# Extra matmuls on the tensor engine during the first group's row-maxima phase, replacing the idle-matmul hook

A Trainium2 kernel in raw Bass, reviewed for correctness before it was run.

## The reference

~~~python
import numpy as np
import jax
import jax.numpy as jnp
def _softmax(x, axis=-1):
    return jax.nn.softmax(x, axis=axis)
def _gelu(x):
    return jax.nn.gelu(x, approximate=True)
def _silu(x):
    return jax.nn.silu(x)
def _sigmoid(x):
    return jax.nn.sigmoid(x)
def _layernorm(x, axis=-1, eps=1e-05):
    m = jnp.mean(x, axis=axis, keepdims=True)
    v = jnp.var(x, axis=axis, keepdims=True)
    return (x - m) / jnp.sqrt(v + eps)
def _scatter_add(tgt, idx, src, axis=0):
    return tgt.at[idx].add(src)
def _segment_sum(src, seg, n):
    return jax.ops.segment_sum(src, seg, n)
kernel_name = 'mk_decoder_postln_d1_seqx_r8_f3f241'
def setup_inputs(seed: int=0):
    np.random.seed(seed)
    _w = jnp.asarray
    def _rec_inputs():
        import jax
        import jax.numpy as jnp
        _rk = jax.random.key(seed)
        x = 0.0001212 + 1 * jax.random.normal(jax.random.fold_in(_rk, 1), (4, 256, 256), jnp.float32)
        _lenS = 256 - jax.random.randint(jax.random.fold_in(_rk, 7), (4,), 0, max(1, 256 // 4) + 1, jnp.int32)
        _lenS2 = 256 - jax.random.randint(jax.random.fold_in(_rk, 8), (4,), 0, max(1, 256 // 4) + 1, jnp.int32)
        _ctx_2048P = jax.random.normal(jax.random.fold_in(_rk, 11), (4, 16, 256), jnp.float32)
        _ctx_2048c = jax.random.dirichlet(jax.random.fold_in(_rk, 511), 0.3 * jnp.ones((16,), jnp.float32), (4, 256))
        _ctx_2048t = jnp.einsum('bsk,bkd->bsd', _ctx_2048c, _ctx_2048P)
        _ctx_2048t = _ctx_2048t * jax.lax.rsqrt(jnp.mean(jnp.square(_ctx_2048t)) + 1e-12) * 0.953939
        ctx_2048 = 0.000173663 + 1.0001 * (_ctx_2048t + 0.3 * jax.random.normal(jax.random.fold_in(_rk, 611), (4, 256, 256), jnp.float32))
        return (x, ctx_2048)
    x, ctx_2048 = _rec_inputs()
    def _L0_attn_setup():
        import jax, jax.numpy as jnp
        import numpy as np
        D_MODEL = 256
        N_HEADS = 32
        N_KV_HEADS = 8
        D_K = D_MODEL // N_HEADS
        REPS = N_HEADS // N_KV_HEADS
        B, S = (2, 256)
        key = jax.random.key(seed)
        ks = jax.random.split(key, 6)
        sd = 1.0 / np.sqrt(D_MODEL)
        return {'x': jax.random.normal(ks[0], (B, S, D_MODEL), jnp.float32), 'Wq': jax.random.normal(ks[1], (D_MODEL, N_HEADS * D_K), jnp.float32) * sd, 'bq': jnp.zeros((N_HEADS * D_K,), jnp.float32), 'Wk': jax.random.normal(ks[2], (D_MODEL, N_KV_HEADS * D_K), jnp.float32) * sd, 'bk': jnp.zeros((N_KV_HEADS * D_K,), jnp.float32), 'Wv': jax.random.normal(ks[3], (D_MODEL, N_KV_HEADS * D_K), jnp.float32) * sd, 'bv': jnp.zeros((N_KV_HEADS * D_K,), jnp.float32), 'Wo': jax.random.normal(ks[4], (N_HEADS * D_K, D_MODEL), jnp.float32) * sd, 'bo': jnp.zeros((D_MODEL,), jnp.float32)}
    _L0_attn_all = _L0_attn_setup()
    _L0_attn_in = {k: v for k, v in _L0_attn_all.items() if k in ('Wq', 'bq', 'Wk', 'bk', 'Wv', 'bv', 'Wo', 'bo')}
    del _L0_attn_all
    def _L0_xattn_setup():
        import jax, jax.numpy as jnp
        import numpy as np
        B_DIM, T_DIM, C_DIM = (16, 128, 256)
        def _wkv(w, u, k, v):
            Bn, Tn, Cn = k.shape
            NEG_INF = jnp.float32(-1e+38)
            def step(carry, kv_t):
                p, q, o = carry
                kt, vt = kv_t
                no = jnp.maximum(o, u + kt)
                A = jnp.exp(o - no)
                E = jnp.exp(u + kt - no)
                y = (A * p + E * vt) / (A * q + E)
                no2 = jnp.maximum(w + o, kt)
                A2 = jnp.exp(w + o - no2)
                E2 = jnp.exp(kt - no2)
                return ((A2 * p + E2 * vt, A2 * q + E2, no2), y)
            init = (jnp.zeros((Bn, Cn), k.dtype), jnp.zeros((Bn, Cn), k.dtype), jnp.full((Bn, Cn), NEG_INF, k.dtype))
            kT = jnp.moveaxis(k, 1, 0)
            vT = jnp.moveaxis(v, 1, 0)
            _, yT = jax.lax.scan(step, init, (kT, vT))
            return jnp.moveaxis(yT, 0, 1)
        key = jax.random.key(seed)
        k1, k2, k3, k4 = jax.random.split(key, 4)
        w = -jnp.exp(jax.random.normal(k1, (C_DIM,), jnp.float32))
        u = jax.random.normal(k2, (C_DIM,), jnp.float32)
        k = jax.random.normal(k3, (B_DIM, T_DIM, C_DIM), jnp.float32)
        v = jax.random.normal(k4, (B_DIM, T_DIM, C_DIM), jnp.float32)
        return {'B': B_DIM, 'T': T_DIM, 'C': C_DIM, 'w': w, 'u': u, 'k': k, 'v': v}
    _L0_xattn_all = _L0_xattn_setup()
    _L0_xattn_in = {k: v for k, v in _L0_xattn_all.items() if k in ('w', 'u')}
    del _L0_xattn_all
    def _L0_ffn_setup():
        import jax, jax.numpy as jnp
        import numpy as np
        HID = 256
        INTER = 1024
        NEXP = 8
        TOPK = 2
        EPS = 1e-05
        def _mock_fused_moe(x, selected_experts, routing_weights, expert_weight):
            y = jnp.einsum('bsh,hd->bsd', x, expert_weight)
            scale = routing_weights.sum(axis=-1, keepdims=True)
            return y * scale
        key = jax.random.key(seed)
        ks = jax.random.split(key, 6)
        s = lambda fan_in: 1.0 / np.sqrt(fan_in)
        return {'hidden_states': jax.random.normal(ks[0], (4, 512, HID), dtype=jnp.float32), 'gate_w': jax.random.uniform(ks[1], (HID, NEXP), jnp.float32, -s(HID), s(HID)), 'up_w': jax.random.uniform(ks[2], (HID, INTER), jnp.float32, -s(HID), s(HID)), 'down_w': jax.random.uniform(ks[3], (INTER, HID), jnp.float32, -s(INTER), s(INTER)), 'expert_weight': jax.random.normal(ks[4], (HID, HID), dtype=jnp.float32), 'ln_gamma': jnp.ones((HID,), jnp.float32), 'ln_beta': jnp.zeros((HID,), jnp.float32)}
    _L0_ffn_all = _L0_ffn_setup()
    _L0_ffn_in = {k: v for k, v in _L0_ffn_all.items() if k in ('gate_w', 'up_w', 'down_w', 'expert_weight', 'ln_gamma', 'ln_beta')}
    del _L0_ffn_all
    return {'x': x, 'ctx_2048': ctx_2048, 'L0_attn_Wq': _L0_attn_in['Wq'], 'L0_attn_bq': _L0_attn_in['bq'], 'L0_attn_Wk': _L0_attn_in['Wk'], 'L0_attn_bk': _L0_attn_in['bk'], 'L0_attn_Wv': _L0_attn_in['Wv'], 'L0_attn_bv': _L0_attn_in['bv'], 'L0_attn_Wo': _L0_attn_in['Wo'], 'L0_attn_bo': _L0_attn_in['bo'], 'L0_xattn_w': _L0_xattn_in['w'], 'L0_xattn_u': _L0_xattn_in['u'], 'L0_ffn_gate_w': _L0_ffn_in['gate_w'], 'L0_ffn_up_w': _L0_ffn_in['up_w'], 'L0_ffn_down_w': _L0_ffn_in['down_w'], 'L0_ffn_expert_weight': _L0_ffn_in['expert_weight'], 'L0_ffn_ln_gamma': _L0_ffn_in['ln_gamma'], 'L0_ffn_ln_beta': _L0_ffn_in['ln_beta']}
def reference(x, ctx_2048, L0_attn_Wq, L0_attn_bq, L0_attn_Wk, L0_attn_bk, L0_attn_Wv, L0_attn_bv, L0_attn_Wo, L0_attn_bo, L0_xattn_w, L0_xattn_u, L0_ffn_gate_w, L0_ffn_up_w, L0_ffn_down_w, L0_ffn_expert_weight, L0_ffn_ln_gamma, L0_ffn_ln_beta):
    import jax
    import jax.numpy as jnp
    def _L0_attn_ref(x, Wq, bq, Wk, bk, Wv, bv, Wo, bo):
        import jax, jax.numpy as jnp
        import numpy as np
        D_MODEL = 256
        N_HEADS = 32
        N_KV_HEADS = 8
        D_K = D_MODEL // N_HEADS
        REPS = N_HEADS // N_KV_HEADS
        B, S = (2, 256)
        b, s, _ = x.shape
        Q = (x @ Wq + bq).reshape(b, s, N_HEADS, D_K).transpose(0, 2, 1, 3)
        K = (x @ Wk + bk).reshape(b, s, N_KV_HEADS, D_K).transpose(0, 2, 1, 3)
        V = (x @ Wv + bv).reshape(b, s, N_KV_HEADS, D_K).transpose(0, 2, 1, 3)
        K = jnp.repeat(K, REPS, axis=1)
        V = jnp.repeat(V, REPS, axis=1)
        scores = jnp.einsum('bhqd,bhkd->bhqk', Q, K) / jnp.sqrt(jnp.float32(D_K))
        attn = jax.nn.softmax(scores, axis=-1)
        out = jnp.einsum('bhqk,bhkd->bhqd', attn, V)
        out = out.transpose(0, 2, 1, 3).reshape(b, s, N_HEADS * D_K)
        return out @ Wo + bo
    def _L0_xattn_ref(B, T, C, w, u, k, v):
        import jax, jax.numpy as jnp
        import numpy as np
        B_DIM, T_DIM, C_DIM = (16, 128, 256)
        def _wkv(w, u, k, v):
            Bn, Tn, Cn = k.shape
            NEG_INF = jnp.float32(-1e+38)
            def step(carry, kv_t):
                p, q, o = carry
                kt, vt = kv_t
                no = jnp.maximum(o, u + kt)
                A = jnp.exp(o - no)
                E = jnp.exp(u + kt - no)
                y = (A * p + E * vt) / (A * q + E)
                no2 = jnp.maximum(w + o, kt)
                A2 = jnp.exp(w + o - no2)
                E2 = jnp.exp(kt - no2)
                return ((A2 * p + E2 * vt, A2 * q + E2, no2), y)
            init = (jnp.zeros((Bn, Cn), k.dtype), jnp.zeros((Bn, Cn), k.dtype), jnp.full((Bn, Cn), NEG_INF, k.dtype))
            kT = jnp.moveaxis(k, 1, 0)
            vT = jnp.moveaxis(v, 1, 0)
            _, yT = jax.lax.scan(step, init, (kT, vT))
            return jnp.moveaxis(yT, 0, 1)
        return _wkv(w, u, k, v)
    def _L0_ffn_ref(hidden_states, gate_w, up_w, down_w, expert_weight, ln_gamma, ln_beta):
        import jax, jax.numpy as jnp
        import numpy as np
        HID = 256
        INTER = 1024
        NEXP = 8
        TOPK = 2
        EPS = 1e-05
        def _mock_fused_moe(x, selected_experts, routing_weights, expert_weight):
            y = jnp.einsum('bsh,hd->bsd', x, expert_weight)
            scale = routing_weights.sum(axis=-1, keepdims=True)
            return y * scale
        residuals = hidden_states
        logits = jnp.einsum('bsh,he->bse', hidden_states, gate_w)
        routing_weights, selected_experts = jax.lax.top_k(logits, TOPK)
        h = jnp.einsum('bsh,hi->bsi', residuals, up_w)
        h = jnp.square(jax.nn.relu(h))
        shared_out = jnp.einsum('bsi,ih->bsh', h, down_w)
        moe_out = _mock_fused_moe(hidden_states, selected_experts, routing_weights, expert_weight)
        y = shared_out + moe_out
        mu = y.mean(axis=-1, keepdims=True)
        var = jnp.mean(jnp.square(y - mu), axis=-1, keepdims=True)
        return (y - mu) * jax.lax.rsqrt(var + EPS) * ln_gamma + ln_beta
    x = _layernorm(x + _L0_attn_ref(x, L0_attn_Wq, L0_attn_bq, L0_attn_Wk, L0_attn_bk, L0_attn_Wv, L0_attn_bv, L0_attn_Wo, L0_attn_bo), axis=-1)
    x = _layernorm(x + _L0_xattn_ref(4, 256, 256, L0_xattn_w, L0_xattn_u, x, ctx_2048), axis=-1)
    x = _layernorm(x + _L0_ffn_ref(x, L0_ffn_gate_w, L0_ffn_up_w, L0_ffn_down_w, L0_ffn_expert_weight, L0_ffn_ln_gamma, L0_ffn_ln_beta), axis=-1)
    return x
_drawn_inputs = setup_inputs
def setup_inputs(seed=0):
    import zlib
    import numpy as np
    out = dict(_drawn_inputs(seed))
    spreads = {'L0_attn_bq': (0.0, 0.679),
     'L0_attn_bk': (0.0, 0.8),
     'L0_attn_bv': (0.0, 0.1),
     'L0_attn_bo': (0.0, 0.1),
     'L0_ffn_ln_gamma': (1.0, 0.2),
     'L0_ffn_ln_beta': (0.0, 0.1)}
    factors = {}
    for name, (base, spread) in spreads.items():
        noise = np.random.default_rng([zlib.crc32(name.encode()), seed]).standard_normal(out[name].shape)
        drawn = base * np.exp(spread * noise) if base else spread * noise
        out[name] = jnp.asarray(drawn.astype(out[name].dtype))
    for name, factor in factors.items():
        out[name] = (out[name] * factor).astype(out[name].dtype)
    return out
~~~

## The kernel before

This version passed the check below.

Parts that the change does not touch are left out, as marked.

~~~python
import concourse.bass as bass
from concourse import mybir
from contextlib import ExitStack
import numpy as np
def decoder_layer(nc, x, x_cols, ctx_cols, w_qk, w_post, up_w, down_w, out):
    fp32, bf16 = mybir.dt.float32, mybir.dt.bfloat16
    ALU = mybir.AluOpType
    ACT = mybir.ActivationFunctionType
    AX = mybir.AxisListType.X
    B, T, D = out.shape
    P = 128
    TT = T // P
    CT = D // P
    HD = 8
    KVD = 64
    NG = KVD // HD
    REP = D // KVD
    GS = 4
    NSET = NG // GS
    HS = GS * REP
    PARTS = 3
    HT = 2
    HALF = P // HT
    HH = HS // HT
    JH = GS // HT
    BLOCKS = [(0, 0), (0, 1), (1, 0), (0, 2), (1, 1), (2, 0)]
    SCALE = float(np.float32(1.0) / np.sqrt(np.float32(HD)))
    NI = 8
    NE = 8
    EPS = 1e-5
    NEG = -1e38
    ONE_PAIR = 1.0 + 2.0 ** -9 - 2.0 ** -16
    UNITS = 16
    PERIOD = TT * UNITS
    GROUPS = TT * B
    CHUNKS = [(b, (h,)) for b in range(B) for h in range(TT)]
    NC = len(CHUNKS)
    WIDE = sum(b < B - 1 for b, tiles in CHUNKS)
    PAIRING = 15
    AT = {
# ... lines 41 to 125 left out
        "xbo": (228, 229, 531, 532, 671, 909, 980, 1061),
        "att": (243, 424, 541, 588, 742, 946, 1067, 1193),
        "att_e": (244, 425, 542, 594, 743, 947, 1068, 1200),
        "op": (259, 439, 555, 622, 756, 964, 1079, 1202),
        "h1": (267, 440, 567, 627, 759, 969, 1102, 1203),
        "st0": (280, 463, 605, 628, 760, 971, 1106, 1204),
        "var0": (287, 474, 623, 642, 773, 978, 1107, 1205),
        "pow0": (288, 475, 638, 643, 800, 979, 1108, 1216),
        "nor0": (302, 487, 649, 663, 801, 995, 1116, 1217),
        "x1": (318, 499, 650, 692, 818, 1013, 1121, 1218),
        "x1_e": (319, 500, 659, 711, 819, 1023, 1127, 1220),
        "top0": (327, 513, 661, 718, 847, 1033, 1128, 1225),
        "top1": (343, 518, 660, 722, 836, 1044, 1134, 1226),
        "del0": (351, 534, 662, 725, 852, 1035, 1135, 1227),
        "del1": (352, 533, 667, 739, 863, 1045, 1137, 1228),
        "re0": (360, 535, 677, 747, 898, 1046, 1147, 1235),
        "re2": (368, 558, 672, 748, 873, 1047, 1155, 1247),
        "re3": (377, 543, 700, 763, 864, 1048, 1154, 1248),
        "re1": (400, 540, 683, 740, 865, 1050, 1141, 1231),
        "ex0": (404, 546, 693, 772, 903, 1065, 1163, 1236),
        "den0": (405, 564, 704, 798, 919, 1085, 1165, 1245),
        "den1": (406, 570, 705, 799, 920, 1089, 1166, 1246),
        "nv0": (407, 574, 694, 796, 928, 1084, 1164, 1244),
        "ex1": (417, 559, 707, 807, 932, 1074, 1169, 1249),
        "yd0": (418, 580, 714, 808, 933, 1090, 1172, 1254),
        "num0": (421, 601, 749, 811, 931, 1114, 1170, 1251),
        "yd1": (426, 581, 728, 849, 975, 1097, 1179, 1262),
        "nv1": (431, 617, 786, 856, 1007, 1091, 1184, 1250),
        "num1": (435, 606, 750, 812, 953, 1115, 1171, 1255),
        "yn0": (436, 618, 780, 826, 954, 1117, 1185, 1257),
        "ln": (442, 602, 729, 850, 976, 1098, 1180, 1266),
        "rx": (443, 603, 730, 853, 1014, 1105, 1191, 1267),
        "unit": (453, 621, 731, 862, 1015, 1119, 1194, 1275),
        "yn1": (454, 634, 787, 857, 1008, 1118, 1186, 1259),
        "raw": (455, 635, 788, 870, 1016, 1143, 1192, 1274),
        "y": (480, 636, 789, 872, 1030, 1144, 1195, 1276),
        "yt": (483, 645, 790, 875, 1036, 1152, 1207, 1285),
        "h2": (485, 646, 804, 888, 1053, 1153, 1208, 1286),
        "st1": (486, 647, 805, 889, 1054, 1160, 1209, 1287),
        "var1": (501, 655, 806, 890, 1055, 1161, 1210, 1288),
        "pow1": (502, 658, 815, 891, 1082, 1167, 1223, 1289),
        "nor1": (511, 669, 828, 900, 1083, 1168, 1224, 1290),
        "x2": (512, 676, 833, 917, 1103, 1175, 1229, 1298),
        "x2_e": (515, 684, 843, 918, 1104, 1176, 1230, 1300),
        "expert0": (527, -1, 1019, -1, 1125, -1, 1292, -1),
        "tp0": (552, -1, 1020, -1, 1126, -1, 1310, -1),
        "eo0": (553, -1, 1028, -1, 1132, -1, 1311, -1),
        "x2b": (554, 670, 1148, 1196, 1232, 1233, 1234, 1297),
        "up0": (572, 723, 897, 934, 1156, 1182, 1268, 1306),
        "up1": (573, 738, 914, 949, 1157, 1199, 1269, 1307),
        "re_0": (579, 744, 916, 950, 1158, 1201, 1270, 1317),
        "sq0": (585, 779, 939, 951, 1187, 1212, 1271, 1321),
        "up2": (591, 761, 846, 965, 1173, 1222, 1242, 1308),
        "up3": (592, 771, 859, 966, 1177, 1238, 1243, 1319),
        "re_1": (612, 791, 869, 985, 1178, 1241, 1261, 1325),
        "sq1": (644, 817, 940, 1094, 1211, 1260, 1294, 1326),
        "down0_0": (648, -1, 1037, -1, 1206, -1, 1293, -1),
        "down0_1": (673, -1, 1038, -1, 1213, -1, 1295, -1),
        "down0_2": (674, -1, 1063, -1, 1214, -1, 1296, -1),
        "down0_3": (675, -1, 1064, -1, 1215, -1, 1299, -1),
        "h3": (687, 845, 1077, 1120, 1221, 1284, 1312, 1340),
        "expert1": (-1, 688, -1, 992, -1, 1252, -1, 1301),
        "st2": (689, 866, 1086, 1123, 1263, 1291, 1313, 1341),
        "tp1": (-1, 709, -1, 993, -1, 1253, -1, 1323),
        "eo1": (-1, 721, -1, 1018, -1, 1256, -1, 1324),
        "down1_0": (-1, 792, -1, 1078, -1, 1272, -1, 1322),
        "down1_1": (-1, 822, -1, 1092, -1, 1279, -1, 1328),
        "down1_2": (-1, 823, -1, 1109, -1, 1280, -1, 1329),
        "down1_3": (-1, 835, -1, 1110, -1, 1281, -1, 1336),
        "var2": (868, 899, 1087, 1124, 1264, 1309, 1314, 1342),
        "pow2": (896, 952, 1088, 1133, 1265, 1315, 1320, 1343),
        "nor2": (912, 973, 1093, 1197, 1277, 1316, -1, -1),
        "h4": (927, 1056, 1151, 1198, 1278, 1318, 1333, 1345),
        "st3": (977, 1057, 1188, 1237, 1302, 1330, 1334, 1346),
        "var3": (984, 1058, 1189, 1239, 1303, 1331, 1335, 1347),
        "pow3": (1039, 1059, 1190, 1240, 1304, 1332, 1338, 1348),
        "nor3": (1040, 1066, 1219, 1282, 1305, 1337, 1339, 1350),
        "store": (1049, 1258, 1273, 1283, 1327, 1344, 1349, 1351),
    }
    WARM = 8
    TICKS = range(max(max(v) for v in AT.values()) + 1)
    SQ_POOL = ()
    LOAD_AFTER = (0, 0, 0, 0, 0, 12, 24, 0, 0, 40, 0, 0, 0, 0)
    PARCELS = ((0,), (1,))
    NP = len(PARCELS)
    SCORE_MAX, SCORE_EXP, MAX_OF, EXP_OF = ({tick: n for n, tick in enumerate(AT[name])}
                                            for name in ("score_max", "score_exp", "max", "exp"))
    def before(p, batches=1):
        return max([q + 1 for q in range(p) if CHUNKS[q][0] <= CHUNKS[p][0] - batches
                    and set(CHUNKS[q][1]) & set(CHUNKS[p][1])], default=0)
    def chunk_of(b, tile):
        return next(p for p, (batch, tiles) in enumerate(CHUNKS) if batch == b and tile in tiles)
    def columns_of(p):
        tiles = CHUNKS[p][1]
        return slice(tiles[0] * P, (tiles[-1] + 1) * P)
    def width(p):
        return P * len(CHUNKS[p][1])
    def up_count(p):
        return NI * width(p) // (2 * T)
    DOWN_PARTS = 4
    ectx = ExitStack()
    with ectx:
        def sb(name, shape, dt=fp32):
            return ectx.enter_context(nc.sbuf_tensor(name, shape, dt))
        def ps(name, shape, dt=fp32):
            return ectx.enter_context(nc.psum_tensor(name, shape, dt))
        def sem(name):
            return ectx.enter_context(nc.semaphore(name))
        def flat(ap):
            return ap.rearrange("p a b -> p (a b)")
        qk_sb = sb("qk_sb", [P, w_qk.shape[1]])
        post_sb = sb("post_sb", [P, w_post.shape[1]])
        up_sb = sb("up_sb", [P, CT, NI * P])
        down_sb = sb("down_sb", [P, NI, D])
        def columns(packed, at, n):
            return packed[:, at:at + n]
        KV_COLS = CT * 2 * KVD + NSET + 1
        wkv_cols = columns(qk_sb, 0, CT * 2 * KVD).rearrange("p (c n) -> p c n", c=CT)
        wq_cols = columns(qk_sb, KV_COLS, CT * D).rearrange("p (c n) -> p c n", c=CT)
        bq_sb = columns(qk_sb, CT * 2 * KVD, NSET)
        bkv_sb = columns(qk_sb, CT * 2 * KVD + NSET, 1)
        wo_sb = columns(post_sb, 0, CT * D).rearrange("p (c n) -> p c n", c=CT)
        expert_sb = columns(post_sb, CT * D, CT * (D + NE)).rearrange("p (c n) -> p c n", c=CT)
        VECS = CT * (2 * D + NE)
        bo_sb = columns(post_sb, VECS, D)
        gamma_sb = columns(post_sb, VECS + D, D)
        beta_sb = columns(post_sb, VECS + 2 * D, D)
        decay_sb = columns(post_sb, VECS + 3 * D, CT)
        bonus_sb = columns(post_sb, VECS + 3 * D + CT, CT)
        ident = sb("ident", [P, P])
        ident_bf = sb("ident_bf", [P, P], bf16)
        minus_half = sb("minus_half", [P, TT])
        x_in = [sb(f"x_in{b}", [P, TT, D]) for b in range(B)]
        x_t = [sb(f"x_t{b}", [P, CT, T]) for b in range(B)]
        ctx_t = [sb(f"ctx_t{b}", [P, CT, T]) for b in range(B)]
        q_parts = [sb(f"q_parts{i}", [P, PARTS, NSET, T], bf16) for i in range(2)]
        k_parts = [sb(f"k_parts{i}", [KVD, PARTS, T], bf16) for i in range(2)]
        kv_rest = [sb(f"kv_rest{i}", [2 * KVD, T]) for i in range(2)]
        k_rest, v_t = [kv[0:KVD] for kv in kv_rest], [kv[KVD:2 * KVD] for kv in kv_rest]
        q_rows = [sb(f"q_rows{b}", [P, NSET, HH, T], bf16) for b in range(B)]
        k_rows = [sb(f"k_rows{b}", [P, NSET * JH, T], bf16) for b in range(B)]
        sel_q = flat(up_sb[:, :, :]).bitcast(bf16)[:, 0:PARTS * P * HD].rearrange("p (a x i r) -> p a x i r", a=PARTS, x=HH, r=HD)
        sel_k = flat(down_sb[:, :, :]).bitcast(bf16)[0:KVD, 0:PARTS * KVD * HD] \
            .rearrange("p (a x i r) -> p a x i r", a=PARTS, x=NSET * JH, r=HD)
        one_row = sb("one_row", [P, 1])
        v_cols = [sb(f"v_cols{b}", [P, TT * NSET, GS * 32 + HS]) for b in range(B)]
        maxima = [sb(f"maxima{i}", [P, NSET, HT, HD, HH]) for i in range(2)]
        maxima_hi = [m[:].rearrange("p g u a h -> p (g u a h)").bitcast(bf16)
                     .rearrange("p (g u a h z) -> p g u a h z", g=NSET, u=HT, a=HD, z=2)[:, :, :, :, :, 1]
                     for m in maxima]
        max_t = sb("max_t", [P, NSET, P], bf16)
        probs = [sb(f"probs{i}", [P, REP * P]) for i in range(8)]
        heads_t = [sb(f"heads_t{i}", [P, REP * P]) for i in range(2)]
        inv_sum = sb("inv_sum", [P, NSET, REP * GS])
        att = sb("att", [P, TT, CT, P])
        att_t = sb("att_t", [P, CT, T])
        h1 = sb("h1", [P, TT, D])
        x1 = [sb(f"x1_{i}", [P, TT, D]) for i in range(2)]
        x1_t = sb("x1_t", [P, CT, T])
        bonus_decay = sb("bonus_decay", [P, 2, CT])
        delta = sb("delta", [P, CT, T])
# ... lines 287 to 314 left out
        ps_max = [ps(f"ps_max{i}", [P, 2, T]) for i in range(2)]
        ps_exp = [ps(f"ps_exp{i}", [P, REP * P]) for i in range(2)]
        ps_heads = [ps(f"ps_heads{i}", [P, REP * P]) for i in range(2)]
        ps_a = ps("ps_a", [P, 2 * T])
        ps_b = ps("ps_b", [P, 2 * T])
# ... lines 320 to 344 left out
        s_sel_zero, s_sel_q, s_sel_k, s_one_row = sem("s_sel_zero"), sem("s_sel_q"), sem("s_sel_k"), sem("s_one_row")
        s_ksel, s_krow0, s_qsel, s_qrow0 = sem("s_ksel"), sem("s_krow0"), sem("s_qsel"), sem("s_qrow0")
        s_krows = [sem(f"s_krows{b}") for b in range(B)]
        s_max_mm = sem("s_max_mm")
# ... lines 349 to 389 left out
        A_BY = in_order([(name, b) for name in ("k", "q0", "q1", "v") for b in range(B)
# ... lines 391 to 393 left out
        A_USE = {use: i for i, use in enumerate(A_BY)}
# ... lines 395 to 402 left out
        def first_step(use):
            name, p = use
            return (f"up{2 * int(name[1])}" if name[0] == "u" else f"{name}_0" if name[0] == "d" else name), p
        ffn_banks = [ps_b[:, :], flat(ps_max[0][:, :, :]), flat(ps_max[1][:, :, :]), ps_exp[0][:, :], ps_exp[1][:, :],
                     ps_heads[0][:, :]]
        def ffn_bank(name, p):
# ... lines 409 to 413 left out
        FFN_USES = [(name, p) for p in range(NC)
                    for name in [f"expert{i}" for i in CHUNKS[p][1]] + [f"u{u}" for u in range(up_count(p))]
                    + [f"down{i}" for i in CHUNKS[p][1]]]
        FFN_USE = {}
# ... lines 418 to 448 left out
        def q_row_copies(engine, b, g, qp, among=range(PARTS)):
            for r, block in enumerate(BLOCKS):
                if block[0] == qp and block[1] in among:
                    engine.dma_start(row_block(q_rows[b][:, g], r), q_parts[b % 2][:, qp, g, :]) \
                        .then_inc(s_rows[b][g], 16)
        def k_row_copies(engine, b, kp):
            for r, block in enumerate(BLOCKS):
                if block[1] == kp:
                    engine.dma_start(row_block(k_rows[b][:, :, :], r), k_parts[b % 2][:, kp, :]) \
                        .then_inc(s_krows[b], 16)
        def rows_of_part(side, part):
# ... lines 460 to 471 left out
        SEL_COPIES = sum(len([r for r in runs(rows_of_part(0, part)) if r]) for part in range(PARTS))
        k_banks = [ps_b, ps_exp[1]]
        q_banks = [ps_exp[0], ps_heads[0], ps_b, ps_exp[1]]
        def q_bank(b, g):
            return ps_heads[g][:, 0:T] if b == 0 else ps_a[:, 0:T]
        block = ectx.enter_context(nc.Block())
        @block.sync
        def _(sp):
# ... lines 480 to 493 left out
            for tick in TICKS:
# ... lines 495 to 512 left out
                for s in range(GROUPS):
                    b, h = s // TT, s % TT
                    for n, sets in enumerate(PARCELS):
                        if AT[f"mc{n}"][s] == tick:
                            a_done(sp, (f"m{n}", s))
                            for g in sets:
                                sp.dma_start(row_block(q_rows[b][:, g, :, h * P:h * P + P], len(BLOCKS)),
                                             max_t[:, g, :]).then_inc(s_mrows[s % 3][g], 16)
                for p, (b, tiles) in enumerate(CHUNKS):
                    if AT["store"][p] == tick:
                        chunk_done(sp, s_out, p)
                        if len(tiles) == TT:
                            sp.dma_start(out[b].rearrange("(t p) c -> p t c", p=P), y_out[:]).then_inc(s_store[tiles[0]], 16)
                        else:
                            i = tiles[0]
                            sp.dma_start(out[b, i * P:i * P + P, :], y_out[:, i, :]).then_inc(s_store[tiles[0]], 16)
            for i in range(TT):
                sp.wait_ge(s_store[i], 16 * stores(NC, i))
        @block.tensor
        def _(pe):
            def open_a(use):
                if A_USE[use] >= 1:
                    a_done(pe, A_BY[A_USE[use] - 1])
            def open_ffn(name, p):
                k, n = ffn_bank(name, p), FFN_USE[name, p]
                if n >= 1:
                    pe.wait_ge(s_ffn_read[k], n)
                elif k in (1, 2):
                    pe.wait_ge(s_max, UNITS * GROUPS)
                elif k in (3, 4):
                    pe.wait_ge(s_exp, UNITS * GROUPS)
                elif k == 5:
                    pe.wait_ge(s_att, GROUPS - 1)
            def transposes(src, p):
                n = width(p)
                for c in range(CT):
                    for k, i in enumerate(CHUNKS[p][1]):
                        last = nc.tensor.transpose(ps_a[:, c * n + k * P:c * n + k * P + P],
                                                   src[:, i, c * P:c * P + P], ident[:, :])
                last.then_inc(s_a, 1)
            def maxima_unit(s, i):
                n, b, h = UNITS * s + i, s // TT, s % TT
                g, j, half = maxima_of(i)
                at, jj = HALF * (j // JH), j % JH
                if b == 0:
                    if h == 0 and i % 8 == 0:
                        pe.wait_ge(s_krow0, g + 1)
                    if h == 0 and g == 0:
                        pe.wait_ge(s_qrow0, 2 * jj + half + 1)
                elif h == 0 and i == 0:
                    pe.wait_ge(s_krows[b], 16 * len(BLOCKS))
                if h == 0 and i % 8 == 0 and (b >= 1 or g >= 1):
                    pe.wait_ge(s_rows[b][g], 16 * len(BLOCKS))
                if n >= 2:
                    pe.wait_ge(s_max, n - 1)
                for r in range(2):
                    last = nc.tensor.matmul(ps_max[n % 2][:, r, :],
                                            q_rows[b][at:at + HALF, g, REP * jj + 2 * half + r, h * P:h * P + P],
                                            k_rows[b][at:at + HALF, JH * g + jj, :], start=True, stop=True)
                last.then_inc(s_max_mm, 1)
            def exp_unit(s, i):
                n, b, h = UNITS * s + i, s // TT, s % TT
                g, kt, j = i // 8, (i // 4) % 2, i % 4
                at, jj = HALF * (j // JH), j % JH
                if i % 8 == 0:
                    pe.wait_ge(s_mrows[s % 3][g], 16 * (s // 3 + 1))
                if n >= 2:
                    pe.wait_ge(s_exp, n - 1)
                nc.tensor.matmul(ps_exp[n % 2][:, :], k_rows[b][at:at + HALF, JH * g + jj, kt * P:kt * P + P],
                                 q_rows[b][at:at + HALF, g, REP * jj:REP * jj + REP, h * P:h * P + P],
                                 start=True, stop=True).then_inc(s_exp_mm, 1)
            def pv_group(s, i):
                n, b = 4 * s + i, s // TT
                g, kt = i // 2, i % 2
                if s % TT == 0 and i == 0:
                    a_done(pe, ("v", b))
                pe.wait_ge(s_exp, 4 * n + 4)
                if i == 0 and s < 2:
                    pe.wait_ge(s_qrest[s], 1)
                if i == 0 and s >= 2:
                    pe.wait_ge(s_att, s - 1)
                for j in range(GS):
                    at = (NSET * kt + g) * (GS * 32 + HS) + 32 * j - HS * g
                    last = nc.tensor.matmul(ps_heads[s % 2][32 * j:32 * j + 32, :], flat(v_cols[b][:, :, :])[:, at:at + 32],
                                            probs[(4 * n + j) % 8][:, :], start=(i == 0), stop=(i == 2 * NSET - 1))
                last.then_inc(s_pv, 1)
            def idle_matmul(src):
                nc.tensor.matmul(ps_exp[0][:, :], src[:, 0:P], src[:, 0:P].rearrange("p (a t) -> p a t", a=1)
                                 .broadcast_to([P, REP, P]), start=True, stop=True)
            pe.wait_ge(s_warm, 1)
            for i in range(WARM):
                idle_matmul(flat(max_t[:, :, :]))
            pe.wait_ge(s_ident, 2)
            for tick in TICKS:
                n = SCORE_EXP.get(tick)
                if n is not None:
                    exp_unit(n // UNITS, n % UNITS)
                n = SCORE_MAX.get(tick)
                if n is not None:
                    maxima_unit(n // UNITS, n % UNITS)
                for kp, done in enumerate((s_k1, s_k2, s_k3)):
                    if AT["ksel"][kp] == tick:
                        pe.wait_ge(done, 1)
                        if kp == 0:
                            pe.wait_ge(s_sel_k, SEL_COPIES)
                        for x in range(NSET * JH):
                            ins = nc.tensor.matmul(k_banks[x // 2][:, x % 2 * T:x % 2 * T + T],
                                                   sel_k[:, kp, x].rearrange("p i r -> p (i r)"), k_parts[0][:, kp, :],
                                                   start=(kp == 0 and x % 2 == 0),
                                                   stop=(kp == PARTS - 1 and x % 2 == 1))
                            if kp == PARTS - 1 and x % 2 == 1:
                                ins.then_inc(s_ksel, 1)
                for x, bank in enumerate(q_banks):
                    for qp, done in enumerate((s_q1, s_q2, s_q3)):
                        if AT[f"qsel{x}"][qp] == tick:
                            pe.wait_ge(done[0], 1)
                            if x == 0 and qp == 0:
                                pe.wait_ge(s_sel_q, SEL_COPIES)
                            if x == 1 and qp == 0:
                                pe.wait_ge(s_qrest[0], 1)
                            if x >= 2 and qp == 0:
                                pe.wait_ge(s_krow0, x - 1)
                            for y in range(2):
                                ins = nc.tensor.matmul(bank[:, y * T:y * T + T], sel_q[:, qp, 2 * x + y].rearrange("p i r -> p (i r)"),
                                                       q_parts[0][:, qp, 0, :],
                                                       start=(qp == 0 and y == 0), stop=(qp == PARTS - 1 and y == 1))
                            if qp == PARTS - 1:
                                ins.then_inc(s_qsel, 1)
                if tick in AT.get("idle", ()):
                    idle_matmul(ident_bf)
                for b in range(B):
                    if AT["k"][b] == tick:
                        if b == 0:
                            pe.wait_ge(s_wkv, 16)
                        open_a(("k", b))
                        pe.wait_ge(s_xt[b], 16)
                        for c in range(CT):
                            last = nc.tensor.matmul(ps_a[:, 0:T], wkv_cols[:, c, :], x_t[b][:, c, :],
                                                    start=(c == 0), stop=(c == CT - 1))
                        last.then_inc(s_a, 1)
                    for g in range(NSET):
                        if AT[f"q{g}"][b] == tick:
                            if b == 0:
                                pe.wait_ge(s_wq, 16)
                            else:
                                open_a((f"q{g}", b))
                            pe.wait_ge(s_xt[b], 16)
                            for c in range(CT):
                                last = nc.tensor.matmul(q_bank(b, g), wq_cols[:, c, g * P:g * P + P],
                                                        x_t[b][:, c, :], start=(c == 0), stop=(c == CT - 1))
                            last.then_inc(s_q0 if b == 0 else s_a, 1)
                    if AT["v"][b] == tick:
                        open_a(("v", b))
                        a_done(pe, ("k", b))
                        for i in range(TT):
                            last = nc.tensor.transpose(ps_a[:, i * KVD:i * KVD + KVD], v_t[b % 2][:, i * P:i * P + P],
                                                       ident[KVD:P, KVD:P])
                        last.then_inc(s_a, 1)
                for s in range(GROUPS):
                    for n, sets in enumerate(PARCELS):
                        if AT[f"m{n}"][s] == tick:
                            open_a((f"m{n}", s))
                            pe.wait_ge(s_mparts[n], s + 1)
                            for g in sets:
                                last = nc.tensor.transpose(ps_a_bf[:, g * P:g * P + P],
                                                           maxima_hi[s % 2][:, g].rearrange("p u a h -> p (u a h)"),
                                                           ident_bf[:, :])
                            last.then_inc(s_a, 1)
                    for i in range(2 * NSET):
                        if AT[f"pv{i}"][s] == tick:
                            pv_group(s, i)
                    if AT["ht"][s] == tick:
                        pe.wait_ge(s_heads, s + 1)
                        for r in range(REP):
                            last = nc.tensor.transpose(ps_heads[s % 2][:, r * P:r * P + P],
                                                       heads_t[s % 2][:, r * P:r * P + P], ident[:, :])
                        last.then_inc(s_headst, 1)
                for p, (b, tiles) in enumerate(CHUNKS):
                    n = width(p)
                    if AT["att"][p] == tick:
                        open_a(("att", p))
                        pe.wait_ge(s_att, TT * b + tiles[-1] + 1)
                        for c in range(CT):
                            for k, i in enumerate(tiles):
                                last = nc.tensor.transpose(ps_a[:, c * n + k * P:c * n + k * P + P], att[:, i, c, :],
                                                           ident[:, :])
                        last.then_inc(s_a, 1)
                    if AT["op"][p] == tick:
                        if p == 0:
                            pe.wait_ge(s_w_post, 16)
                        open_a(("op", p))
                        a_done(pe, ("att", p))
                        for k, i in enumerate(tiles):
                            for c in range(CT):
                                last = nc.tensor.matmul(ps_a[:, k * D:k * D + D], att_t[:, c, i * P:i * P + P],
                                                        wo_sb[:, c, :], start=(c == 0), stop=(c == CT - 1))
                        last.then_inc(s_a, 1)
                    if AT["x1"][p] == tick:
                        open_a(("x1", p))
                        chunk_done(pe, s_x1, p)
                        transposes(x1[b % 2], p)
                    if AT["yt"][p] == tick:
                        open_a(("yt", p))
                        pe.wait_ge(s_y, p + 1)
                        for k, i in enumerate(tiles):
                            for c in range(CT):
                                last = nc.tensor.transpose(ps_a[:, k * D + c * P:k * D + c * P + P],
                                                           y_t[:, c, i * P:i * P + P], ident[:, :])
                        last.then_inc(s_a, 1)
                    if AT["x2"][p] == tick:
# ... lines 723 to 725 left out
                    for i in tiles:
                        if AT[f"expert{i}"][p] == tick:
# ... lines 728 to 730 left out
                            for c in range(CT):
                                last = nc.tensor.matmul(ffn_banks[k][:, 0:D + NE], x2_t[:, c, i * P:i * P + P],
                                                        expert_sb[:, c, :], start=(c == 0), stop=(c == CT - 1))
                            last.then_inc(s_ffn[k], 1)
                    per_bank = NI // up_count(p)
                    for u in range(up_count(p)):
                        for half in range(2):
# ... lines 738 to 745 left out
                            for v in range(half * per_bank // 2, (half + 1) * per_bank // 2):
                                m = per_bank * u + v
                                for c in range(CT):
                                    last = nc.tensor.matmul(ffn_banks[k][:, v * n:v * n + n],
                                                            up_sb[:, c, m * P:m * P + P], x2_t[:, c, columns_of(p)],
                                                            start=(c == 0), stop=(c == CT - 1))
                            if half == 1:
                                last.then_inc(s_ffn[k], 1)
                    for i in tiles:
                        for part in range(DOWN_PARTS):
# ... lines 756 to 762 left out
                            for m in range(part * ms, (part + 1) * ms):
                                if i == tiles[0] and m % per_bank == 0:
                                    pe.wait_ge(s_inner, ups_before(p) + m // per_bank + 1)
                                last = nc.tensor.matmul(down_part(p, i), inner_t[:, m, i * P:i * P + P],
                                                        down_sb[:, m, :], start=(m == 0), stop=(m == NI - 1))
                            if part == DOWN_PARTS - 1:
                                last.then_inc(s_ffn[ffn_bank(f"down{i}", p)], 1)
        @block.scalar
        def _(act):
# ... lines 772 to 788 left out
            for tick in TICKS:
                n = EXP_OF.get(tick)
                if n is not None:
                    act.wait_ge(s_exp_mm, n + 1)
                    if n >= 8:
                        act.wait_ge(s_pv, (n - 8) // 4 + 1)
                    nc.scalar.activation(probs[n % 8][:, :], ps_exp[n % 2][:, :], ACT.Exp,
                                         scale=SCALE).then_inc(s_exp, 1)
                for x in range(2):
                    if AT["kev"][x] == tick:
                        act.wait_ge(s_ksel, x + 1)
                        act.wait_ge(s_one_row, 1)
                        nc.scalar.activation(flat(k_rows[0][:, 2 * x:2 * x + 2, :]), k_banks[x][:, :],
                                             ACT.Identity, bias=one_row[:, 0:1]).then_inc(s_krow0, 1)
                for x in range(4):
                    if AT["qev"][x] == tick:
                        act.wait_ge(s_qsel, x + 1)
                        nc.scalar.activation(flat(q_rows[0][:, 0, 2 * x:2 * x + 2, :]), q_banks[x][:, :],
                                             ACT.Copy).then_inc(s_qrow0, 1)
                for b in range(B):
                    if AT["kv"][b] == tick:
# ... lines 810 to 944 left out
        def _(gp):
# ... lines 946 to 953 left out
            gp.wait_ge(s_ident, 1)
            gp.tensor_copy(ident_bf[:], ident[:]).then_inc(s_ident, 1)
            for i in range(2):
                gp.memset(maxima[i][:, :, :, PARTS:HD], 0.0).then_inc(s_zeros, 1)
# ... lines 958 to 965 left out
            for tick in TICKS:
                for b in range(1, B):
                    if AT["clear_k"][b] == tick:
                        gp.memset(flat(k_rows[b][:, :, :]).bitcast(fp32), ONE_PAIR).then_inc(s_ones, 1)
                    if AT["clear_q"][b] == tick:
                        gp.memset(q_rows[b][:].rearrange("p g h t -> p (g h t)").bitcast(fp32), 0.0).then_inc(s_ones, 1)
                    if AT["clear_v"][b] == tick:
                        own(gp.memset(v_cols[b][:], 0.0))
# ... lines 974 to 1111 left out
        def _(dve):
# ... lines 1113 to 1148 left out
            nc.vector.tensor_reduce(one_row[:, :], ident[:, :].rearrange("p (i r) -> p r i", r=HD)[:, len(BLOCKS):len(BLOCKS) + 1, :],
                                    AX, ALU.max).then_inc(s_one_row, 1)
            nc.vector.memset(q_rows[0][:, 1], 0.0).then_inc(s_q0_zero, 1)
            for tick in TICKS:
                n = MAX_OF.get(tick)
                if n is not None:
                    s, i = n // UNITS, n % UNITS
                    g, j, half = maxima_of(i)
                    dve.wait_ge(s_max_mm, n + 1)
                    if i == 0 and s >= 2:
                        for k in range(NP):
                            a_filled(dve, (f"m{k}", s - 2))
                    at = REP * (j % JH) + 2 * half
                    nc.vector.tensor_reduce(maxima[s % 2][:, g, j // JH, 0, at:at + 2], ps_max[n % 2][:, :, :], AX,
                                            ALU.max, negate=True).then_inc(s_max, 1)
                if AT["kr"][0] == tick:
                    dve.wait_ge(s_wkv, 16)
# ... lines 1166 to 1193 left out
                for s in range(GROUPS):
# ... lines 1195 to 1210 left out
                    if AT["hn"][s] == tick:
# ... lines 1212 to 1220 left out
                        nc.vector.tensor_tensor(
                            att[:, h, :, :].rearrange("p g (x d) -> p g x d", d=HD), view[:, :, :, 0:HD],
                            inv_sum[:, :, :].rearrange("p g (x d) -> p g x d", d=1)
                            .broadcast_to([P, NSET, REP * GS, HD]), ALU.mult).then_inc(s_att, 1)
                for p, (b, tiles) in enumerate(CHUNKS):
                    cols, n = columns_of(p), width(p)
# ... lines 1227 to 1311 left out
                    if AT["y"][p] == tick:
# ... lines 1313 to 1316 left out
                        nc.vector.scalar_tensor_tensor(y_t[:, :, cols], y_den[:, :, cols], 2.0, y_num[:, :, cols],
                                                       ALU.subtract, ALU.mult, reverse0=True).then_inc(s_y, 1)
                    if AT["h2"][p] == tick:
                        a_filled(dve, ("yt", p))
# ... lines 1321 to 1375 left out
INPUTS = ["x", "x_cols", "ctx_cols", "w_qk", "w_post", "up_w", "down_w"]
# ... lines 1377 to 1406 left out
def kernel(**inputs):
# ... lines 1408 to 1413 left out
    for name in INPUTS:
        a = np.ascontiguousarray(laid[name])
        arrays[f"in_{name}"] = a
        args.append(nc.dram_tensor(f"in_{name}", a.shape, mybir.dt.from_np(a.dtype), kind="ExternalInput").ap())
    args.append(nc.dram_tensor("out_y", shape, mybir.dt.float32, kind="ExternalOutput").ap())
# ... lines 1419 to 1422 left out
~~~

## The change

The change keeps the PE array active early in the score pipeline, so that its clock has risen before the exponential and value matmuls begin. After each of the first group's maxima units 3 to 13, the PE issues one additional 512-column matmul on score operands already in SBUF. The result goes to the first exponential bank, which real work later overwrites with `start=True`. The old tick-driven `idle` hook is dropped, and no semaphore count changes.

~~~diff
--- before.py
+++ after.py
@@ -202,8 +202,9 @@
         "nor3": (1040, 1066, 1219, 1282, 1305, 1337, 1339, 1350),
         "store": (1049, 1258, 1273, 1283, 1327, 1344, 1349, 1351),
     }
     WARM = 8
+    RAMP = range(3, 14)
     TICKS = range(max(max(v) for v in AT.values()) + 1)
     SQ_POOL = ()
     LOAD_AFTER = (0, 0, 0, 0, 0, 12, 24, 0, 0, 40, 0, 0, 0, 0)
     PARCELS = ((0,), (1,))
@@ -595,8 +596,13 @@
                     at = (NSET * kt + g) * (GS * 32 + HS) + 32 * j - HS * g
                     last = nc.tensor.matmul(ps_heads[s % 2][32 * j:32 * j + 32, :], flat(v_cols[b][:, :, :])[:, at:at + 32],
                                             probs[(4 * n + j) % 8][:, :], start=(i == 0), stop=(i == 2 * NSET - 1))
                 last.then_inc(s_pv, 1)
+            def keep_busy():
+                pe.wait_ge(s_krow0, 1)
+                pe.wait_ge(s_qrow0, 2)
+                nc.tensor.matmul(ps_exp[0][:, :], k_rows[0][0:HALF, 0, 0:P], q_rows[0][0:HALF, 0, 0:REP, 0:P],
+                                 start=True, stop=True)
             def idle_matmul(src):
                 nc.tensor.matmul(ps_exp[0][:, :], src[:, 0:P], src[:, 0:P].rearrange("p (a t) -> p a t", a=1)
                                  .broadcast_to([P, REP, P]), start=True, stop=True)
             pe.wait_ge(s_warm, 1)
@@ -609,8 +615,10 @@
                     exp_unit(n // UNITS, n % UNITS)
                 n = SCORE_MAX.get(tick)
                 if n is not None:
                     maxima_unit(n // UNITS, n % UNITS)
+                    if n in RAMP:
+                        keep_busy()
                 for kp, done in enumerate((s_k1, s_k2, s_k3)):
                     if AT["ksel"][kp] == tick:
                         pe.wait_ge(done, 1)
                         if kp == 0:
@@ -637,10 +645,8 @@
                                                        q_parts[0][:, qp, 0, :],
                                                        start=(qp == 0 and y == 0), stop=(qp == PARTS - 1 and y == 1))
                             if qp == PARTS - 1:
                                 ins.then_inc(s_qsel, 1)
-                if tick in AT.get("idle", ()):
-                    idle_matmul(ident_bf)
                 for b in range(B):
                     if AT["k"][b] == tick:
                         if b == 0:
                             pe.wait_ge(s_wkv, 16)
~~~

## The check

The check is the build for the chip, then a run in the instruction-level simulator with its race detector on. The run must end, and the outputs must be finite and agree with the reference within bounds. The ways it can end:

A. it passes
B. a data race: two accesses to the same memory (SBUF, PSUM or DRAM) that nothing orders, a PSUM bank conflict among them
C. a semaphore race: a wait that different increments can meet, or an increment or clear that is not ordered with a wait and can change what the wait sees
D. deadlock or hang: instructions wait on each other for ever, whether the build finds the cycle, the simulator stops, or the run times out
E. NaN or inf turns up in an output or on the way
F. wrong values: finite, but they differ from the reference by more than the check allows
G. a read of memory that was never written or still holds another tile's data, or an access out of bounds
H. the build refuses the kernel: no space, an operand or instruction that the hardware rules do not allow, or a check of the builder such as low-precision accumulation
I. the chip stops the program with an error

## The review, before the run

**Counts and deadlock.** `keep_busy` increments nothing, so every PE count stays as it was. Its waits are `s_krow0 >= 1` and `s_qrow0 >= 2`. Group 0 maxima units already wait on `s_krow0` at `g + 1` and on `s_qrow0` at `2 * jj + half + 1`. By unit 3 the selections that feed these waits should be earlier in PE order, and the semaphores only rise. No cycle is visible. Removing the `idle` branch removes only dummy work.

**Operands and shape.** REP = 4, HALF = 64 and HH = 8. The stationary operand is [64, 128] and the moving operand is [64, 4, 128], giving 512 fp32 columns, which is one bank. This is the form `exp_unit` already uses. `k_rows[0][:, 0:2]` is filled by `kev` 0. Heads 0:4 of `q_rows[0][:, 0]` are filled by `qev` 0 and 1. The two waits cover both fills, so nothing unwritten is read.

**PSUM bank `ps_exp[0]`.** Its earlier use is `q_banks[0]`, read by `qev` 0. `s_qrow0 >= 2` puts that read before the overwrite. `k_banks[1]` and `q_banks[3]` are `ps_exp[1]`. The next reader is the Exp of unit 0, which waits on `s_exp_mm`. This is safe if every `keep_busy` precedes exp unit 0 in PE order. Otherwise the PE would rewrite a bank ScalarE is reading, because `keep_busy` has no `s_exp` wait. The `score_exp` ticks are not shown, so this stays open.

**`q_rows[0]`, set 0, columns 0:128.** This place deserves the least trust. `keep_busy` reads all 64 partitions of the half, so it includes the row block `len(BLOCKS)` that carries the negated maxima. SP writes that block: `sp.dma_start(row_block(q_rows[b][:, g, :, h * P:h * P + P], len(BLOCKS)), max_t[:, g, :])`. For s = 0 and g = 0 the write covers all eight heads and columns 0:128, so it overlaps the read exactly.

What orders the write after PE reads is the chain from maxima units 0 to 7, through `m0[0]`'s transposes and the `max_t` evacuation, to `a_done(sp, ("m0", 0))`. It covers only PE instructions issued before `m0[0]`. Original units 8 to 15 belong to set 1 and read `q_rows[..., 1, ...]`, so they never touched set 0 while that DMA flew. `PARCELS = ((0,), (1,))` exists so set 0's maxima can leave early while set 1's are computed.

`RAMP = range(3, 14)` adds set 0 reads after units 8 to 13. Any of these after `m0[0]` has no wait on `s_mrows[0][0]` and is not in the chain SP waits for. The first PE wait on that semaphore is in `exp_unit`.

**Where `m0[0]` probably falls.** Its tick is not shown. A 512-column fp32 reduction from PSUM costs about 120 + 512 cycles at 0.96 GHz, or 0.66 µs. After maximum 7 the residual splits of 16 values per partition should take about a microsecond. The PE reaches unit 9 before maximum 8 finishes, so `m0[0]` fits near unit 10 to 12.

The Trainium skill's DMA page gives a fixed cost of about 2 µs per DMA, so exp unit 0 lands three or more units later. Ending the ramp at 13 looks like stopping before exp unit 0, which is the bank's limit. That leaves reads after roughly units 11 to 13 beside the DMA. The change is safe only if `m0[0]` comes after unit 13, and no visible line says so.

**Values.** The products are discarded and the operands are finite. Even a torn read of the maxima rows affects only scratch. The output should stay correct, so the exposure is the race detector.

**Other columns and batches.** Group 1's maxima DMA writes columns 128:256, which `keep_busy` does not read. Batches 1 and up use other tensors.

Chances: A 0.28, B 0.66, C 0.01, D 0.02, E 0.005, F 0.01, G 0.005, H 0.01, I 0.00.

Forecast: B

## The result

The version failed with a data race.

~~~text
RaceCondition: Single-core race (core 0)
WRITE(q_rows0) without proper synchronization with prior op READ(q_rows0) which is PE instruction #83, but this WRITE is only synchronized with PE instructions through #80. The current op is SDMA packets on HWDGE queue of SP (qSPDynamicHW) engines 0,1,2,3,4,5,6,7,8,9,10,11,12,13,14,15 (#11 on engine 0).
Prior Instruction I-394 :  PE Matmult wait:S[s_qrow0]>=2 out=[dt.float32@ps_exp0_set:[[512, 128], [1, 512]]] in=[dt.bfloat16@q_rows0_set:[[4096, 64], [256, 4], [1, 128]], dt.bfloat16@k_rows0_set:[[1024, 64], [1, 128]]] start_tensor_calc=True stop_tensor_calc=True tile_size=(64, 128) tile_position=(0, 0) 
Current Instruction I-70 :  SP DMACopy wait:S[s_a_read]>=3 out=[dt.bfloat16@q_rows0_set+24576:[[32768, 16], [256, 8], [1, 128]]] in=[dt.bfloat16@max_t_set:[[256, 128], [1, 1], [1, 128]]] queue=qSPDynamicHW mode=Copy oob_is_err=True cce_op=AluOpType.bypass single_packet=False ant_dge_precooked=False  update:S[s_mrows0_0]+=16
~~~

## The repair

A later version passed the same check. Against the failing version:

~~~diff
--- before.py
+++ after.py
@@ -594,19 +594,19 @@
                     pe.wait_ge(s_att, s - 1)
                 for j in range(GS):
                     at = (NSET * kt + g) * (GS * 32 + HS) + 32 * j - HS * g
                     last = nc.tensor.matmul(ps_heads[s % 2][32 * j:32 * j + 32, :], flat(v_cols[b][:, :, :])[:, at:at + 32],
                                             probs[(4 * n + j) % 8][:, :], start=(i == 0), stop=(i == 2 * NSET - 1))
                 last.then_inc(s_pv, 1)
             def keep_busy():
                 pe.wait_ge(s_krow0, 1)
                 pe.wait_ge(s_qrow0, 2)
-                nc.tensor.matmul(ps_exp[0][:, :], k_rows[0][0:HALF, 0, 0:P], q_rows[0][0:HALF, 0, 0:REP, 0:P],
+                nc.tensor.matmul(ps_exp[0][:, :], k_rows[0][0:HALF, 0, 0:P], q_rows[0][0:HALF, 0, 0:REP, P:2 * P],
                                  start=True, stop=True)
             def idle_matmul(src):
                 nc.tensor.matmul(ps_exp[0][:, :], src[:, 0:P], src[:, 0:P].rearrange("p (a t) -> p a t", a=1)
                                  .broadcast_to([P, REP, P]), start=True, stop=True)
             pe.wait_ge(s_warm, 1)
             for i in range(WARM):
                 idle_matmul(flat(max_t[:, :, :]))
             pe.wait_ge(s_ident, 2)
             for tick in TICKS:
~~~

## Why

**The fault.** `keep_busy` reads live score operands: `q_rows[0][0:HALF, 0, 0:REP, 0:P]`. Under `if n in RAMP:` it runs after group 0's maxima units 3 to 13. Its waits, `s_krow0` and `s_qrow0`, order it after the fills of those bytes. For the calls issued after group 0's `m0` transpose, nothing orders the read before the next write to them.

That write is the group 0, set 0 maxima copy on SP: `row_block(q_rows[b][:, g, :, h * P:h * P + P], len(BLOCKS))` with b = 0, g = 0, h = 0. The message identifies it. Each partition of `q_rows0` holds 2 × 8 × 256 = 4096 elements. Offset 24576 is 6 × 4096, so the write starts at partition 6, which is `len(BLOCKS)`. Step 32768 is eight partitions, so it covers 6, 14, …, 126, all eight heads and columns 0 to 127. The PE read covers partitions 0 to 63, heads 0 to 3 and columns 0 to 127. They share partitions 6, 14, …, 62, four heads and 128 columns.

**Why nothing orders them.** SP waits through `a_done(sp, ("m0", 0))`, which appears as `S[s_a_read]>=3`. That covers the `m0` transpose for group 0 and the PE instructions issued before it. A `keep_busy` issued later in the PE stream is outside the chain, and it does not wait for the copy's completion semaphore.

The checker says this directly: the write is synchronized through PE #80 and the read is #83. A maxima unit issues two matmuls and then `keep_busy`, which fits that gap. The ticks that would tie #83 to a unit are left out, so the unit is not fixed here.

The existing code had no such access. Units 0 to 7 read set 0 and must precede the `m0` transpose, because its maxima come from them. Units 8 to 15 read set 1. `exp_unit` reads set 0 again only after `pe.wait_ge(s_mrows[s % 3][g], 16 * (s // 3 + 1))`.

**The repair.** One slice changes, from `0:P` to `P:2 * P`. Group 0's copy writes columns 0 to 127, so it no longer shares bytes with the read.

The copy that does write columns 128 to 255 of set 0 belongs to group 1 (h = 1). It waits for `m0` of group 1. That transpose waits on `pe.wait_ge(s_mparts[n], s + 1)`, whose producer is left out but which must follow the maxima of units 16 to 23. All `keep_busy` calls end at unit 13, earlier in the same PE stream. The order therefore comes from data dependences and does not depend on timing.

The new columns are initialised: `qev` fills `q_rows[0][:, 0, 2 * x:2 * x + 2, :]` over all 256 columns, and `s_qrow0 >= 2` covers heads 0 to 3. The matmul keeps its shape, so the activity it provides is the same. The conflict is cured, not hidden.

**What the repair left alone.** The two waits, `RAMP`, the output bank `ps_exp[0]` and the removed `idle` branch are unchanged by the repair, and that version passed. In particular, writing `ps_exp[0]` from `keep_busy` was accepted in this schedule. Ending `RAMP` before the group 0 `m0` tick should also remove the race, with fewer extra matmuls (not run).

**Not settled.** The message reports one read. How many later `keep_busy` calls also lay outside the chain is not shown.

## On a chip

Probably only the checker objects as far as results go: by the code, the racing matmul only reads `q_rows[0]`, its product in `ps_exp[0]` is discarded, and `exp_unit` overwrites that bank with `start=True`. The Trainium skill's page on SBUF says engine and DMA accesses use separate ports and do not contend. No run on a chip is shown.

## The review in hindsight

The review forecast B and named the right pair of accesses. The deciding step was to ask what SP's wait covers: "Any of these after `m0[0]` has no wait on `s_mrows[0][0]` and is not in the chain SP waits for." It also saw why the old code was clean, since units 8 to 15 read set 1 while set 0's copy is in flight. It expected the checker to be what objects, as it was, and the outputs to stay correct, which the code supports but no run of this version shows.

One statement is loose. "it overlaps the read exactly" holds for the set and the columns, not for the partitions and heads. The copy touches every eighth partition from 6 to 126 and eight heads, while the read takes partitions 0 to 63 and four heads. The shared bytes are eight partitions by four heads by 128 columns. `row_block(..., len(BLOCKS))` and the slice `0:HALF, 0, 0:REP` already pointed that way, and the conclusion is unaffected.

The placement of `m0[0]` near unit 10 to 12 was a timing estimate. The message confirms that at least one extra read follows the covered PE instructions, but not the unit. The other open point, `ps_exp[0]`, is closed by the repaired version passing with that output unchanged.

## What to carry to other kernels

A matmul whose result is discarded still reads its operands, so it needs an order against the next writer of those bytes as well as against their fill. When filler work is added, list every later write to the operand, including a DMA into a few partitions of the tile, and check that the writer's wait covers the last filler in program order. Waits on the producer do not give that order. Here, reading bytes whose next write already depends on later matmuls, which complete in program order, removed this race without a new semaphore; the fill of the chosen bytes and the next user of the filler's output still need their own check.
